# A change to a kernel

A Trainium2 kernel in Tile for eight cores. Each change is traced through the code before it is run; then its result is given, and at the end why.

## The inputs

From the reference program:

~~~python
kernel_name = 'mk_adaln_ffn_d1_seqx_r4_30d875'
~~~

The reference program's inputs, by name, type and shape, before any split over the cores:

~~~text
x: bfloat16 [2, 1024, 256]
cond_1024: bfloat16 [2, 256]
L0_cond_weight: bfloat16 [256, 256]
L0_ffn_router_w: bfloat16 [8, 256]
L0_ffn_router_b: bfloat16 [8]
L0_ffn_lang_w: bfloat16 [4, 256]
L0_ffn_lang_b: bfloat16 [4]
L0_ffn_w1: bfloat16 [8, 256, 1024]
L0_ffn_b1: bfloat16 [8, 1024]
L0_ffn_w2: bfloat16 [8, 1024, 256]
L0_ffn_b2: bfloat16 [8, 256]
~~~

## The kernel

This version passes the check below.

~~~python
from concourse import bass, mybir
from concourse.replica_groups import get_cc_xor_peer_info
P = 128
E = 8
J = 6
C = 16 * J
JG = 2
NG = J // JG
CG = 16 * JG
T = 2
D = 256
KD = 2
H = 1024
M = 8
NL = 4
J0 = 4
PARTS = ((1, 4), (4, 8))
PB = (128, 64)
F32 = mybir.dt.float32
BF = mybir.dt.bfloat16
ALU = mybir.AluOpType
ACTF = mybir.ActivationFunctionType
AX = mybir.AxisListType
ET = mybir.EngineType
ALL = ("core_a", "core_b", "hbm")
def input_shard_spec():
    return {
        "x": (None, ALL, None),
        "L0_ffn_w1": (ALL, None, None),
        "L0_ffn_b1": (ALL, None),
        "L0_ffn_w2": (ALL, None, None),
        "L0_ffn_b2": (ALL, None),
    }
def kernel(tc, ins, outs):
    nc = tc.nc
    out = outs[0]
    x = ins["x"]
    cond = ins["cond_1024"]
    W = ins["L0_cond_weight"]
    rw, rb = ins["L0_ffn_router_w"], ins["L0_ffn_router_b"]
    lw, lb = ins["L0_ffn_lang_w"], ins["L0_ffn_lang_b"]
    w1, b1, w2, b2 = ins["L0_ffn_w1"], ins["L0_ffn_b1"], ins["L0_ffn_w2"], ins["L0_ffn_b2"]
    G = [list(range(8))]
    V, A, PE, PL = nc.vector, nc.scalar, nc.tensor, nc.gpsimd
    with tc.sbuf_pool(name="sb", bufs=1) as sb, tc.psum_pool(name="ps", bufs=1) as ps:
        def st(shape, dt, name):
            return sb.tile(shape, dt, name=name)
        def pa(shape, dt):
            return ps.tile(shape, dt, name="pa", tag="pa", bufs=2)
        def pb(shape, dt):
            return ps.tile(shape, dt, name="pb", tag="pb", bufs=5)
        rx = [st([P, E, KD, CG], BF, f"rx{g}") for g in range(NG)]
        ry = [st([P, JG, D], BF, f"ry{g}") for g in range(NG)]
        ev = [st([P, E, D], BF, f"ev{t}") for t in range(T)]
        shared = [t[:] for t in rx + ry + ev]
        with tc.collective(replica_groups=G, shared_outs=shared, sems=2 * NG + 5) as cc, \
                tc.manual_schedule(engines={ET.PE, ET.DVE, ET.Activation, ET.SP, ET.Pool}):
            sx, sy, so = cc.sems[0:NG], cc.sems[NG:2 * NG], (cc.sems[2 * NG:2 * NG + 2], cc.sems[2 * NG + 2:])
            Wn = st([P, KD, D], BF, "Wn")
            nc.sync.dma_start(out=Wn[:], in_=W.rearrange("(k p) o -> p k o", p=P))
            cn = st([T, D], BF, "cn")
            nc.scalar.dma_start(out=cn[:], in_=cond[:, :])
            xn = st([P, T, D], BF, "xn")
            nc.sync.dma_start(out=xn[:], in_=x.rearrange("b p d -> p b d"))
            Rn = st([12, D], BF, "Rn")
            nc.sync.dma_start(out=Rn[4:12, :], in_=rw[:, :])
            nc.sync.dma_start(out=Rn[0:4, :], in_=lw[:, :])
            eps = st([P, 1], F32, "eps")
            V.memset(eps[:], 1e-8)
            warm = st([P, 1], F32, "warm")
            A.activation(out=warm[:], in_=eps[:], func=ACTF.Sqrt)
            ones = st([P, P], BF, "ones")
            V.memset(ones[:], 1.0)
            nines = st([2, P], BF, "nines")
            V.memset(nines[:], 9.0)
            lp = st([P, T, NL + 1], F32, "lp")
            V.memset(lp[:], 0.0)
            ident = st([P, P], BF, "ident")
            V.memset(ident[:], 0.0)
            PL.affine_select(out=ident[:], in_=ident[:], compare_op=ALU.not_equal, fill=1.0, base=0, pattern=[[-1, P]], channel_multiplier=1)
            brow = st([2, 12], BF, "brow")
            V.memset(brow[:], 0.0)
            tie = st([2, E], F32, "tie")
            PL.iota(tie[:], pattern=[[1, E]], base=0, channel_multiplier=0, allow_small_or_imprecise_dtypes=True)
            V.tensor_scalar(out=brow[:, 4:12], in0=tie[:], scalar1=-(2.0 ** -20), scalar2=None, op0=ALU.mult)
            nc.sync.dma_start(out=brow[0:1, 0:4], in_=lb.rearrange("(o n) -> o n", o=1))
            nc.sync.dma_start(out=brow[0:1, 4:12], in_=rb.rearrange("(o n) -> o n", o=1))
            tri = st([P, P], BF, "tri")
            PL.affine_select(out=tri[:], in_=ones[:], compare_op=ALU.is_ge, fill=0.0, base=0, pattern=[[1, P]], channel_multiplier=-1)
            iot = st([P, C], BF, "iot")
            PL.iota(iot[:], pattern=[[1, C]], base=1, channel_multiplier=0, allow_small_or_imprecise_dtypes=True)
            crow = st([1, E, 16], BF, "crow")
            PL.iota(crow[:], pattern=[[0, E], [1, 16]], base=1, channel_multiplier=0, allow_small_or_imprecise_dtypes=True)
            jrow = st([P, J], F32, "jrow")
            PL.iota(jrow[:], pattern=[[16, J]], base=0, channel_multiplier=0, allow_small_or_imprecise_dtypes=True)
            sel = st([2 * E, 2, E, 16], BF, "sel")
            V.memset(sel[:], 0.0)
            for q in range(2):
                PL.affine_select(out=sel[:, q], in_=sel[:, q], compare_op=ALU.not_equal, fill=1.0, base=-E * q, pattern=[[-1, E], [0, 16]], channel_multiplier=1)
            w1s = st([P, KD, H], BF, "w1s")
            nc.sync.dma_start(out=w1s[:], in_=w1[0].rearrange("(k p) h -> p k h", p=P))
            b1n = st([M, P], BF, "b1n")
            nc.sync.dma_start(out=b1n[:], in_=b1[0].rearrange("(m p) -> m p", p=P))
            w2s = st([P, M, D], BF, "w2s")
            nc.sync.dma_start(out=w2s[:], in_=w2[0].rearrange("(m p) d -> p m d", p=P))
            b2s = st([P, D], BF, "b2s")
            nc.sync.dma_start(out=b2s[:], in_=b2.broadcast_to([P, D]))
            fill_ps = ps.tile([P, P], F32, name="fill", tag="fill", bufs=1)
            def filler(n):
                for _ in range(n):
                    PE.matmul(fill_ps[:], lhsT=ones[:], rhs=ones[:], start=True, stop=True)
            filler(18)
            pc = pa([P, KD, T], BF)
            for k in range(KD):
                PE.transpose(pc[:, k, :], cn[:, k * P:(k + 1) * P], ident[0:T, 0:T])
            csq = st([P, KD, T], BF, "csq")
            A.activation(out=csq[:], in_=pc[:], func=ACTF.Square, scale=1.0 / 16)
            W2q = st([P, KD, D], BF, "W2q")
            V.tensor_tensor(out=W2q[:], in0=Wn[:], in1=Wn[:], op=ALU.mult)
            ys = st([P, KD, T], F32, "ys")
            V.tensor_scalar(out=ys[:], in0=pc[:], scalar1=1.0 / 16, scalar2=None, op0=ALU.mult)
            pWT = [pb([P, D], BF) for k in range(KD)]
            def wt(oc, ic):
                PE.transpose(pWT[oc][:, ic * P:(ic + 1) * P], Wn[:, ic, oc * P:(oc + 1) * P], ident[:])
            wt(0, 0)
            wt(0, 1)
            pd = pb([P, KD, T], F32)
            for oc in range(KD):
                for ic in range(KD):
                    PE.matmul(pd[:, oc, :], lhsT=W2q[:, ic, oc * P:(oc + 1) * P], rhs=csq[:, ic, :], start=ic == 0, stop=ic == KD - 1)
            wt(1, 0)
            wt(1, 1)
            sq = st([P, KD, T], F32, "sq")
            A.activation(out=sq[:], in_=pd[:], func=ACTF.Sqrt, bias=eps[:, 0:1])
            WT = st([P, KD, D], BF, "WT")
            A.copy(out=WT[:, 1], in_=pWT[1][:])
            Wy = st([P, KD, T, D], BF, "Wy")
            for t in range(T):
                for k in range(KD):
                    PL.tensor_scalar(out=Wy[:, k, t, :], in0=Wn[:, k, :], scalar1=ys[:, k, t:t + 1], scalar2=None, op0=ALU.mult)
            ysB = st([P, KD, T, 12], F32, "ysB")
            V.tensor_copy(out=ysB[:, :, :, 0:4], in_=ys[:].unsqueeze(3).broadcast_to([P, KD, T, 4]))
            V.tensor_scalar(out=ysB[:, :, :, 4:12], in0=ys[:].unsqueeze(3).broadcast_to([P, KD, T, 8]), scalar1=10.0, scalar2=None, op0=ALU.mult)
            V.tensor_copy(out=WT[:, 0], in_=pWT[0][:])
            dcol = st([P, KD, T], F32, "dcol")
            V.reciprocal(out=dcol[:], in_=sq[:])
            pxT = pb([P, KD, T, P], BF)
            for t in range(T):
                for k in range(KD):
                    PE.transpose(pxT[:, k, t, :], xn[:, t, k * P:(k + 1) * P], ident[:])
            xT = st([P, KD, T, P], BF, "xT")
            A.copy(out=xT[:], in_=pxT[:])
            A.activation(out=warm[:], in_=xT[:, 0, 0, 0:1], func=ACTF.Exp, scale=0.0)
            pRT = pa([P, KD, 12], BF)
            for k in range(KD):
                PE.transpose(pRT[:, k, :], Rn[:, k * P:(k + 1) * P], ident[0:12, 0:12])
            filler(3)
            RTb = pRT[:].unsqueeze(2).broadcast_to([P, KD, T, 12])
            dcb = dcol[:].unsqueeze(3).broadcast_to([P, KD, T, 12])
            dRh = st([P, KD, T, 12], BF, "dRh")
            V.tensor_tensor(out=dRh[:], in0=RTb, in1=dcb, op=ALU.mult)
            dRf = st([P, KD, T, 12], F32, "dRf")
            V.tensor_tensor(out=dRf[:], in0=RTb, in1=dcb, op=ALU.mult)
            dRl = st([P, KD, T, 12], BF, "dRl")
            V.tensor_tensor(out=dRl[:], in0=dRf[:], in1=dRh[:], op=ALU.subtract)
            dg = st([P, KD, T, P], BF, "dg")
            def diag(t):
                V.tensor_tensor(out=dg[:, :, t], in0=ident[:].unsqueeze(1).broadcast_to([P, KD, P]), in1=dcol[:, :, t:t + 1].broadcast_to([P, KD, P]), op=ALU.mult)
            diag(0)
            pM = pa([P, KD, T, 12], F32)
            for ic in range(KD):
                n = 0
                for part in (dRh, dRl):
                    for oc in range(KD):
                        PE.matmul(pM[:, ic], lhsT=WT[:, oc, ic * P:(ic + 1) * P], rhs=part[:, oc], start=n == 0, stop=n == 3)
                        n += 1
                    if ic == 0 and part is dRh:
                        filler(3)
            Mh = st([P, KD, T, 12], BF, "Mh")
            V.tensor_tensor(out=Mh[:], in0=pM[:], in1=ysB[:], op=ALU.mult)
            Mf = st([P, KD, T, 12], F32, "Mf")
            V.tensor_tensor(out=Mf[:], in0=pM[:], in1=ysB[:], op=ALU.mult)
            Ml = st([P, KD, T, 12], BF, "Ml")
            V.tensor_tensor(out=Ml[:], in0=Mf[:], in1=Mh[:], op=ALU.subtract)
            diag(1)
            pL = pa([P, T, 12], F32)
            PE.matmul(pL[:], lhsT=ones[0:2, :], rhs=brow[:].unsqueeze(1).broadcast_to([2, T, 12]), start=True, stop=False)
            PE.matmul(pL[:, :, 4:12], lhsT=nines[:], rhs=brow[:, 4:12].unsqueeze(1).broadcast_to([2, T, E]), start=False, stop=False)
            filler(1)
            pdr = [pb([P, D], F32) for t in range(T)]
            ph = [pb([P, D], F32) for t in range(T)]
            def d_matmul(t):
                for k in range(KD):
                    PE.matmul(pdr[t][:, k * P:(k + 1) * P], lhsT=ones[:], rhs=dg[:, k, t, :], start=True, stop=True)
            def h0_matmul(t):
                for k in range(KD):
                    PE.matmul(ph[t][:], lhsT=xT[:, k, t, :], rhs=Wy[:, k, t, :], start=k == 0, stop=k == 1)
            def logits(part):
                for t in range(T):
                    for k in range(KD):
                        PE.matmul(pL[:, t, :], lhsT=xT[:, k, t, :], rhs=part[:, k, t, :], start=False, stop=part is Ml and t == 1 and k == 1)
            drow = st([P, T, D], F32, "drow")
            d_matmul(0)
            A.copy(out=drow[:, 0, :], in_=pdr[0][:])
            filler(1)
            logits(Mh)
            filler(2)
            logits(Ml)
            h0_matmul(0)
            filler(8)
            d_matmul(1)
            pmisc = pa([P, 16], F32)
            PE.matmul(pmisc[:, 0:1], lhsT=crow[:].rearrange("p e c -> p (e c)"), rhs=ones[0:1, 0:1], start=True, stop=True)
            PE.matmul(pmisc[:, 8:16], lhsT=b1n[:], rhs=ident[0:M, 0:M], start=True, stop=True)
            h0_matmul(1)
            filler(3)
            h0 = st([P, T, D], BF, "h0")
            def h0_evac(t):
                V.tensor_tensor(out=h0[:, t, :], in0=ph[t][:], in1=drow[:, t, :], op=ALU.mult)
            nmx = st([P, T], F32, "nmx")
            V.tensor_reduce(out=nmx[:], in_=pL[:, :, 0:4], axis=AX.X, op=ALU.max, negate=True)
            for t in range(T):
                A.activation(out=lp[:, t, 0:4], in_=pL[:, t, 0:4], func=ACTF.Exp, bias=nmx[:, t:t + 1])
            A.copy(out=drow[:, 1, :], in_=pdr[1][:])
            misc = st([P, 16], F32, "misc")
            A.copy(out=misc[:, 0:1], in_=pmisc[:, 0:1])
            A.copy(out=misc[:, 8:16], in_=pmisc[:, 8:16])
            cst = st([P, J], F32, "cst")
            PL.tensor_scalar(out=cst[:], in0=jrow[:], scalar1=misc[:, 0:1], scalar2=None, op0=ALU.add)
            h0_evac(0)
            A.activation(out=warm[:], in_=lp[:, 1, 0:1], func=ACTF.Gelu)
            ew = st([P, T, 4], F32, "ew")
            V.tensor_tensor(out=ew[:], in0=lp[:, :, 0:4], in1=lp[:, :, 1:5], op=ALU.add)
            sl = st([P, T], F32, "sl")
            V.tensor_reduce(out=sl[:], in_=lp[:, :, 0:4], axis=AX.X, op=ALU.add)
            rl = st([P, T, E], F32, "rl")
            for t in range(T):
                V.scalar_tensor_tensor(
                    out=rl[:, t, :].rearrange("p (a i) -> p a i", a=2),
                    in0=pL[:, t, 4:12].rearrange("p (a i) -> p a i", a=2), scalar=sl[:, t:t + 1],
                    in1=ew[:, t, :].unsqueeze(1).broadcast_to([P, 2, 4]), op0=ALU.mult, op1=ALU.add)
            mx = st([P, T, 8], F32, "mx")
            for t in range(T):
                V.max(out=mx[:, t, :], in_=rl[:, t, :])
            mask = st([P, T, E], BF, "mask")
            V.tensor_tensor(out=mask[:], in0=rl[:], in1=mx[:, :, 1:2].broadcast_to([P, T, E]), op=ALU.is_ge)
            rs = st([P, T], F32, "rs")
            V.reciprocal(out=rs[:], in_=sl[:])
            h0_evac(1)
            z = st([P, T], F32, "z")
            PL.tensor_tensor(out=z[:].unsqueeze(2), in0=mx[:, :, 0:1], in1=mx[:, :, 1:2], op=ALU.subtract)
            PL.tensor_tensor(out=z[:], in0=z[:], in1=rs[:], op=ALU.mult)
            th = st([P, T], F32, "th")
            A.activation(out=th[:], in_=z[:], func=ACTF.Tanh, scale=0.05)
            hm = st([P, T, E], F32, "hm")
            PL.tensor_scalar(out=hm[:], in0=mask[:], scalar1=0.5, scalar2=None, op0=ALU.mult)
            filler(2)
            pp = pa([P, T, E], F32)
            PE.matmul(pp[:, 0, :], lhsT=tri[:], rhs=mask[:, 0, :], start=True, stop=True)
            PE.matmul(pp[:, 1, :], lhsT=ones[:], rhs=mask[:, 0, :], start=True, stop=False)
            PE.matmul(pp[:, 1, :], lhsT=tri[:], rhs=mask[:, 1, :], start=False, stop=True)
            pos = st([P, T, E, 2], BF, "pos")
            V.tensor_tensor(out=pos[:], in0=pp[:].unsqueeze(3).broadcast_to([P, T, E, 2]), in1=mask[:].unsqueeze(3).broadcast_to([P, T, E, 2]), op=ALU.mult)
            filler(6)
            Dm = [st([P, T, E, CG], BF, f"Dm{g}") for g in range(NG)]
            def tiles(g):
                return range(T) if g * JG < J0 else range(1, T)
            def one_hot(g):
                for t in tiles(g):
                    V.tensor_tensor(
                        out=Dm[g][:, t].rearrange("p e (c r) -> p e c r", r=2),
                        in0=iot[:, g * CG:(g + 1) * CG].rearrange("p (c r) -> p c r", r=2).unsqueeze(1).broadcast_to([P, E, CG // 2, 2]),
                        in1=pos[:, t].unsqueeze(2).broadcast_to([P, E, CG // 2, 2]), op=ALU.is_equal)
            snd = [st([P, E, KD, CG], BF, f"snd{g}") for g in range(NG)]
            pD = {}
            def dispatch(g):
                for k in range(KD):
                    pD[g, k] = pb([P, E, CG], F32)
                for t in tiles(g):
                    for k in range(KD):
                        PE.matmul(pD[g, k][:], lhsT=h0[:, t, k * P:(k + 1) * P], rhs=Dm[g][:, t], start=t == tiles(g)[0], stop=t == 1)
            def send_x(g):
                V.tensor_copy(out=snd[g][:, :, 0, :], in_=pD[g, 0][:])
                A.copy(out=snd[g][:, :, 1, :], in_=pD[g, 1][:])
                n = cc.remote_dma_broadcast_einops(rx[g][:], snd[g][:], remote_sem=sx[g], rearrange="R P S k c -> S P R k c")
                cc.wait_inc(sx[g], n, acquire=[rx[g][:]])
            gm = st([P, T, E], F32, "gm")
            pg = st([P, T, 2 * E], BF, "pg")
            one_hot(0)
            V.tensor_tensor(out=gm[:], in0=rl[:], in1=mx[:, :, 0:1].broadcast_to([P, T, E]), op=ALU.is_ge)
            PL.tensor_tensor(out=gm[:], in0=gm[:], in1=hm[:], op=ALU.subtract)
            PL.tensor_tensor(out=gm[:], in0=gm[:], in1=th[:].unsqueeze(2).broadcast_to([P, T, E]), op=ALU.mult)
            PL.tensor_tensor(out=pg[:, :, E:2 * E], in0=gm[:], in1=hm[:], op=ALU.add)
            A.copy(out=pg[:, :, 0:E], in_=pos[:, :, :, 0])
            dispatch(0)
            one_hot(1)
            dispatch(1)
            send_x(0)
            ppg = pa([2 * E, T, P], BF)
            for t in range(T):
                PE.transpose(ppg[:, t, :], pg[:, t, :], ident[:])
            one_hot(2)
            dispatch(2)
            send_x(1)
            pgT = st([2 * E, T, P], BF, "pgT")
            posB = st([P, T, P], BF, "posB")
            gateB = st([P, T, P], BF, "gateB")
            St = st([P, J, T, P], BF, "St")
            A.copy(out=pgT[:], in_=ppg[:])
            send_x(2)
            filler(4)
            ppb = [pa([P, T, P], F32) for q in range(2)]
            for q in range(2):
                PE.matmul(ppb[q][:], lhsT=sel[:, q].rearrange("p e c -> p (e c)"), rhs=pgT[:], start=True, stop=True)
            V.tensor_copy(out=posB[:], in_=ppb[0][:])
            V.tensor_copy(out=gateB[:], in_=ppb[1][:])
            def smat(j):
                t0 = 0 if j < J0 else 1
                V.scalar_tensor_tensor(out=St[:, j, t0:], in0=posB[:, t0:], scalar=cst[:, j:j + 1], in1=gateB[:, t0:], op0=ALU.is_equal, op1=ALU.mult)
            h1 = [st([P, M, JG, E, 16], BF, f"h1{g}") for g in range(NG)]
            y = [st([P, JG, D], BF, f"y{g}") for g in range(NG)]
            def mm1(g, m):
                p1 = pb([P, E, CG], F32)
                for k in range(KD):
                    PE.matmul(p1[:], lhsT=w1s[:, k, m * P:(m + 1) * P], rhs=rx[g][:, :, k, :], start=k == 0, stop=k == 1)
                A.activation(out=h1[g][:, m].rearrange("p j s c -> p s j c"), in_=p1[:].rearrange("p s (j c) -> p s j c", c=16), func=ACTF.Gelu, bias=misc[:, 8 + m:9 + m])
            def mm2(g, j):
                p2 = pb([P, D], F32)
                for m in range(M):
                    PE.matmul(p2[:], lhsT=h1[g][:, m, j], rhs=w2s[:, m, :], start=m == 0, stop=m == M - 1)
                V.tensor_tensor(out=y[g][:, j, :], in0=p2[:], in1=b2s[:], op=ALU.add)
            def send_y(g):
                n = cc.remote_dma_broadcast_einops(ry[g][:], y[g][:], remote_sem=sy[g], rearrange="R (S c) j d -> S (R c) j d")
                cc.wait_inc(sy[g], n, acquire=[ry[g][:]])
            osb = [st([P, D], BF, f"osb{t}") for t in range(T)]
            tiles_last = (J0 // JG - 1, NG - 1)
            def combine(po, t, g, c0, c1):
                for j in range(JG):
                    PE.matmul(po[:], lhsT=St[:, g * JG + j, t, :], rhs=ry[g][:, j, c0:c1], start=t == 0 and g == j == 0, stop=g == tiles_last[t] and j == JG - 1)
            def store(eng, t, p0, a, b):
                eng.dma_start(out=out[t, a * P:b * P, :].rearrange("(r p) d -> p r d", p=P)[p0:p0 + PB[t]], in_=ev[t][p0:p0 + PB[t], a:b, :])
            def send_o(t):
                n = PB[t]
                for arm in tc.SwitchCoreId([ET.Pool, ET.SP, ET.Activation], n=512):
                    rank = arm.logical % E
                    peers = [get_cc_xor_peer_info(arm.logical - rank + r, r, node_id_4=arm.node_id_4) for r in range(1, E)]
                    if rank:
                        to = peers[rank - 1]
                        q = [q for q, (a, b) in enumerate(PARTS) if a <= rank < b][0]
                        cc.remote_dma(ev[t][0:n, rank, :], osb[t][0:n, :], remote_sem=so[t][q], pid=to.peer_pid, routing_id=to.peer_routing_id, dma_engine_mask=to.peer_dma_mask)
                    if n < P:
                        inc = cc.remote_dma_broadcast_einops(ev[t][n:, :, :], osb[t][n:, :], remote_sem=so[t][-1], repeat="R P d -> S P R d")
                    if rank == 0:
                        nc.sync.dma_start(out=out[t, 0:n, :], in_=osb[t][0:n, :])
                        for q, (a, b) in enumerate(PARTS):
                            cc.wait_inc(so[t][q], sum(p.peer_dma_mask.bit_count() for p in peers[a - 1:b - 1]), acquire=[ev[t][0:n, a:b, :]])
                            store(nc.scalar if t and q else nc.sync, t, 0, a, b)
                    if n < P:
                        cc.wait_inc(so[t][-1], inc, acquire=[ev[t][n:, :, :]])
                        if rank == 0:
                            store(nc.sync, t, n, 0, E)
            for m in range(8):
                mm1(0, m)
            for m in range(3):
                mm1(1, m)
            mm2(0, 0)
            smat(0)
            smat(1)
            for m in range(3, 6):
                mm1(1, m)
            mm2(0, 1)
            send_y(0)
            smat(2)
            smat(3)
            for m in range(6, 8):
                mm1(1, m)
            mm1(2, 0)
            mm2(1, 0)
            mm1(2, 1)
            mm1(2, 2)
            mm1(2, 3)
            mm2(1, 1)
            send_y(1)
            smat(4)
            smat(5)
            for m in range(4, 8):
                mm1(2, m)
            po = pa([P, D], F32)
            combine(po, 0, 0, 0, D)
            combine(po, 0, 1, 0, D)
            V.tensor_tensor(out=osb[0][:], in0=po[:], in1=xn[:, 0, :], op=ALU.add)
            send_o(0)
            mm2(2, 0)
            mm2(2, 1)
            send_y(2)
            half = [pb([P, P], F32) for c in range(2)]
            for c in range(2):
                PE.matmul(half[c][:], lhsT=ident[:], rhs=xn[:, 1, c * P:(c + 1) * P], start=True, stop=False)
                for g in range(NG - 1):
                    combine(half[c], 1, g, c * P, (c + 1) * P)
            for c in range(2):
                combine(half[c], 1, NG - 1, c * P, (c + 1) * P)
            V.tensor_copy(out=osb[1][:, 0:P], in_=half[0][:])
            A.copy(out=osb[1][:, P:], in_=half[1][:])
            send_o(1)
~~~

## The check

Each version is built for the chip and then run in the instruction-level simulator with its race detector on. The run must end, and the outputs must be finite and agree with the reference within bounds. A version can fail by a data race, a semaphore race, a deadlock, NaN or inf, wrong values, a read of memory that it has not written, or a refusal by the build. The simulator fills memory that was never written with NaN and refuses most reads of bytes that still belong to an earlier tile. Tile gives a tile its slot at its first write; tiles of one tag take their slots in the order in which the code first writes them, while other ready work may be reordered; a deadlock over slots is found when the kernel is built. The race detector takes semaphore waits and drains, with what follows from them, as order. Queue order serves between TensorE's matmuls and transposes, except in the row-tile case below; on another engine it does not order a compute instruction's write after an earlier compute instruction's read, whatever the distance. It also counts as data races, when nothing orders them, two engines on one PSUM bank and 32-partition quadrant, reads included; two matmuls from different row tiles of one tiling mode into one bank and quadrant; and two Pool instructions in which different Q7 cores both read or both write the same 16 partitions, the cores being counted from each operand's start partition. A wait on an engine's compute instruction covers its earlier compute instructions. Most reads of SBUF or PSUM bytes last written under another tensor's name are refused, padding included.

## Change 1, to the kernel above

~~~diff
--- before.py
+++ after.py
@@ -324,11 +324,15 @@
                 for k in range(KD):
                     PE.matmul(p1[:], lhsT=w1s[:, k, m * P:(m + 1) * P], rhs=rx[g][:, :, k, :], start=k == 0, stop=k == 1)
                 A.activation(out=h1[g][:, m].rearrange("p j s c -> p s j c"), in_=p1[:].rearrange("p s (j c) -> p s j c", c=16), func=ACTF.Gelu, bias=misc[:, 8 + m:9 + m])
+            def mm2_part(g, j, p2, m0, m1):
+                p2 = pb([P, D], F32) if p2 is None else p2
+                for m in range(m0, m1):
+                    PE.matmul(p2[:], lhsT=h1[g][:, m, j], rhs=w2s[:, m, :], start=m == 0, stop=m == M - 1)
+                if m1 == M:
+                    V.tensor_tensor(out=y[g][:, j, :], in0=p2[:], in1=b2s[:], op=ALU.add)
+                return p2
             def mm2(g, j):
-                p2 = pb([P, D], F32)
-                for m in range(M):
-                    PE.matmul(p2[:], lhsT=h1[g][:, m, j], rhs=w2s[:, m, :], start=m == 0, stop=m == M - 1)
-                V.tensor_tensor(out=y[g][:, j, :], in0=p2[:], in1=b2s[:], op=ALU.add)
+                mm2_part(g, j, None, 0, M)
             def send_y(g):
                 n = cc.remote_dma_broadcast_einops(ry[g][:], y[g][:], remote_sem=sy[g], rearrange="R (S c) j d -> S (R c) j d")
                 cc.wait_inc(sy[g], n, acquire=[ry[g][:]])
@@ -348,15 +352,15 @@
                         to = peers[rank - 1]
                         q = [q for q, (a, b) in enumerate(PARTS) if a <= rank < b][0]
                         cc.remote_dma(ev[t][0:n, rank, :], osb[t][0:n, :], remote_sem=so[t][q], pid=to.peer_pid, routing_id=to.peer_routing_id, dma_engine_mask=to.peer_dma_mask)
-                    if n < P:
-                        inc = cc.remote_dma_broadcast_einops(ev[t][n:, :, :], osb[t][n:, :], remote_sem=so[t][-1], repeat="R P d -> S P R d")
+                    if n < P and rank:
+                        cc.remote_dma_broadcast_einops(ev[t][n:, :, :], osb[t][n:, :], remote_sem=so[t][-1], repeat="R P d -> S P R d")
                     if rank == 0:
                         nc.sync.dma_start(out=out[t, 0:n, :], in_=osb[t][0:n, :])
                         for q, (a, b) in enumerate(PARTS):
                             cc.wait_inc(so[t][q], sum(p.peer_dma_mask.bit_count() for p in peers[a - 1:b - 1]), acquire=[ev[t][0:n, a:b, :]])
                             store(nc.scalar if t and q else nc.sync, t, 0, a, b)
                     if n < P:
-                        cc.wait_inc(so[t][-1], inc, acquire=[ev[t][n:, :, :]])
+                        cc.wait_inc(so[t][-1], 2 * (E - 1), acquire=[ev[t][n:, :, :]])
                         if rank == 0:
                             store(nc.sync, t, n, 0, E)
             for m in range(8):
@@ -375,22 +379,21 @@
             for m in range(6, 8):
                 mm1(1, m)
             mm1(2, 0)
+            mm1(2, 1)
             mm2(1, 0)
-            mm1(2, 1)
-            mm1(2, 2)
-            mm1(2, 3)
             mm2(1, 1)
             send_y(1)
             smat(4)
             smat(5)
-            for m in range(4, 8):
+            for m in range(2, 8):
                 mm1(2, m)
+            p2 = mm2_part(2, 0, None, 0, 2)
             po = pa([P, D], F32)
             combine(po, 0, 0, 0, D)
             combine(po, 0, 1, 0, D)
             V.tensor_tensor(out=osb[0][:], in0=po[:], in1=xn[:, 0, :], op=ALU.add)
             send_o(0)
-            mm2(2, 0)
+            mm2_part(2, 0, p2, 2, M)
             mm2(2, 1)
             send_y(2)
             half = [pb([P, P], F32) for c in range(2)]
~~~

### Trace

1. The diff, hunk by hunk.
 a. `mm2_part(g, j, p2, m0, m1)` is new. It takes one `pb` tile [128,256] F32 (1 KiB per partition, one bank) or continues a given one, reads `h1[g]` and `w2s`, and writes `y[g]` only when `m1 == M`. `mm2` now calls it with 0..8.
 b. `send_o`: the broadcast into `ev[t][n:, :, :]` on `so[t][-1]` now runs only for `n < P and rank`. Its returned count is dropped.
 c. `send_o`: the wait on `so[t][-1]` takes `2 * (E - 1)` = 14 instead of `inc`.
 d. Order: `mm1(2, 1)` comes before `mm2(1, 0)`; `mm1(2, 2)` and `mm1(2, 3)` move after `send_y(1)`, into `range(2, 8)`.
 e. `p2 = mm2_part(2, 0, None, 0, 2)` precedes `po`; `mm2_part(2, 0, p2, 2, M)` follows `send_o(0)`.

2. Hunk a, whole calls. `mm2(g, j)` passes None, so `pb([P, D], F32)` is taken and m runs 0..7. `start` is true at m=0, `stop` at m=7, and the add follows because `m1 == M`. This is the earlier instruction sequence. The add has one PSUM operand (`p2`) and one SBUF operand (`b2s`), and writes SBUF, which is legal on VectorE. Closed.

3. Hunk e, the split group. First part: m=0 with `start=True`, m=1 with neither flag. Second part: m=2..6 with neither, m=7 with `stop=True`, then the add. Can another group clear its `has_written` bits in between? The Trainium skill, on PSUM, states that a first matmul clears the bits of the whole 2 KiB bank over the quadrants written. Between the parts, TensorE writes only `po`, a `pa` tile. Two live tiles never share a bank, so the bits of `p2` stand and m=2 accumulates. Closed.

4. Operands of the split. m=0 and m=1 read `h1[2][:, 0, 0]` and `h1[2][:, 1, 0]`, written by the activations of `mm1(2, 0)` and `mm1(2, 1)`. Both are traced earlier, as are m=2..7 in `range(2, 8)`. So every slice has its writer before its reader, under the same name. Closed.

5. Slots. Does holding `p2` across `send_o(0)` starve `pb`, which has 5 slots? First-write order near the end is `mm1(2,2)`..`mm1(2,7)`, `p2` of (2,0), `p2` of (2,1), `half[0]`, `half[1]`. The six `p1` tiles are each released by their Gelu, which waits on nothing later. After them at most four tiles are live: two `p2` and two `half`. Four fit five slots, and `p2` is released by an add that needs no later `pb` tile. `po` takes a `pa` slot, whose earlier users `ppb` were read by the copies into `posB` and `gateB`. PSUM stays at 2 + 5 + 1 = 8 banks. No slot cycle.

6. Hunk d. `mm2(1, 0)` and `mm2(1, 1)` need `h1[1]` at m=0..7. Those come from `range(3)`, `range(3, 6)` and `range(6, 8)`, all traced before `mm1(2, 0)`. `mm1(2, 0)` and `mm1(2, 1)` need `rx[2]`, sent by `send_x(2)` before any expert work on every rank. `send_y(1)` still follows both adds, and `y[1]` covers j=0 and j=1. No rank waits for something that a peer sends only after waiting on it. Closed.

7. Hunk c, the count. For t=0, `n = PB[0]` = 128, so neither changed branch runs. For t=1, n = 64. Senders are ranks 1..7, and each destination is reached by all seven, itself included when its rank is not zero. A wait of 14 is met if each sender gives two increments per destination. The expression that fixes increments per sender for a broadcast lies inside `remote_dma_broadcast_einops`, which is not printed. The factor 2 over `E - 1` senders agrees with the dropped sender, but the printed lines do not prove it. The wait is left as possibly right.

8. Hunk b, the destination slots. In `send_x`, `rearrange="R P S k c -> S P R k c"` sends the part for expert S on rank R to slot R of `rx` on rank S. So the left R is the sender, and on the right it indexes the slot. In `send_o`, `repeat="R P d -> S P R d"` copies the sender's `osb[t][n:, :]` to every S, into slot R of `ev[t][n:, :, :]`. With all eight ranks sending, slots 0..7 filled. Now ranks 1..7 send: rank 1 fills slot 1, rank 4 slot 4, rank 7 slot 7. Slot 0 would have come from rank 0.

9. Does another line write `ev[1][64:128, 0, :]` on rank 0? The unicast is `cc.remote_dma(ev[t][0:n, rank, :], ...)` under `if rank`, so it touches partitions 0..63 and slots 1..7 only. `ev[t]` is allocated by `st` with its own name and has no memset. The `acquire=[ev[t][n:, :, :]]` on the wait names the bytes but moves no data into them. Nothing writes that block.

10. Who reads it? After the wait, rank 0 runs `store(nc.sync, t, n, 0, E)`. With t=1, p0=64, a=0 and b=8, its source is `ev[1][64:128, 0:8, :]`, slot 0 included, and its destination is rows 64..127 of all eight 128-row blocks of `out[1]`. Could rank 0's rows come instead from `nc.sync.dma_start(out=out[t, 0:n, :], in_=osb[t][0:n, :])`? With n=64 that covers rows 0..63 only. So rows 64..127 of `out[1]` are taken from slot 0: 64 partitions × 256 BF16 values that were never written.

11. Contrast with the unicast half. There the stores run over `PARTS` = (1, 4) and (4, 8), skipping slot 0, and rank 0's own rows come from `osb`. The upper half lost its slot-0 sender, yet its store still begins at 0. The suspicion stands. Ranks 1..7 also leave slot 0 empty, but they do not store `ev`.

12. Weighing. The compute reordering and split accumulation close on slots, bits and writers. The wait of 14 is plausible but depends on unseen code; a mismatch there would hang before the store. Certain on every schedule is rank 0's store reading `ev[1][64:128, 0, :]` without any writer. That memory holds the simulator's NaN, so if the read itself were not refused, NaN would reach `out`. The forecast is a read of memory never written, with NaN in the output as the second form.

Verdict before the run: it reads memory that it has not written, or goes out of bounds (chance of passing: 3 in 100).

### Result

The version read memory that it had not written, or went out of bounds.

~~~text
concourse.bass_interp.WorkerFailure: Worker process crashed during simulation: 1 (exit code 1)
Worker 1 raised RuntimeError: Attempt to read data for sbuf tensor ev1_107 (id: 13) accessed memory that's partially uninitialized
~~~

## Trying a fix

Steps 9 and 10 found it: `ev1_107` is `ev[1]`, read by `store(nc.sync, t, n, 0, E)` with slot 0 unwritten. No printed line ties worker 1 to a rank. Rank 0's rows 64..127 need `osb[1]` as source, and the store must start at slot 1, as `PARTS` does.

~~~diff
--- before.py
+++ after.py
@@ -356,5 +356,5 @@
                         cc.remote_dma_broadcast_einops(ev[t][n:, :, :], osb[t][n:, :], remote_sem=so[t][-1], repeat="R P d -> S P R d")
                     if rank == 0:
-                        nc.sync.dma_start(out=out[t, 0:n, :], in_=osb[t][0:n, :])
+                        nc.sync.dma_start(out=out[t, 0:P, :], in_=osb[t][:])
                         for q, (a, b) in enumerate(PARTS):
                             cc.wait_inc(so[t][q], sum(p.peer_dma_mask.bit_count() for p in peers[a - 1:b - 1]), acquire=[ev[t][0:n, a:b, :]])
@@ -363,5 +363,5 @@
                         cc.wait_inc(so[t][-1], 2 * (E - 1), acquire=[ev[t][n:, :, :]])
                         if rank == 0:
-                            store(nc.sync, t, n, 0, E)
+                            store(nc.sync, t, n, 1, E)
             for m in range(8):
                 mm1(0, m)
~~~

Rank 0's own 128 rows now come from `osb`, and the upper store reads only slots 1..7, each filled by its sender. Together with the lower stores they cover all 1024 rows of `out[1]` once. A pushing broadcast adds 2 per sender, so seven senders give the awaited 14. The remaining risk is a fault hidden behind the read, in the split accumulation or in the senders' conditional broadcast; steps 3 to 5 make the first unlikely. Chance of passing: 88 in 100.

The patched version passed the check.

The run confirms that the unwritten block was the only fault that this check found; the patched version was not run on a chip. The patch cures it: the store starts at slot 1, and `osb[1]` supplies rank 0's rows 64..127. It gives up no part of the change. Restoring rank 0's broadcast would also fill slot 0, but would undo that hunk. No run tested the reordering, the split accumulation or the count of 14 alone.

## Why change 1 failed

The rule that decides the case is the check's: a store from SBUF may not take bytes that nothing wrote. That slot 0 has no writer is in the code. In the kernel that passed first, rank 0 broadcast too, and its own push filled slot 0; that push was the block's only writer, and the store that begins there waited for a count that included it.

On a chip (not run) stale SBUF bytes would go to rows 64..127 of the first block of `out[1]`, so the result would be harmed.

The trace in hindsight. Steps 8 to 10 decided it. Step 12 is false in "a mismatch there would hang before the store": only a count above what arrives would hang, and a wait of 14 with 16 arriving would not. There is no mismatch in any case: a push adds 2 per sender to each receiver, and 7 senders give 14. That resolves step 7, which left the count open because the helper's increment is not printed; the patched version keeps `2 * (E - 1)`. It also keeps the reordering and split accumulation of steps 2 to 6, and it passes.

To carry over. When one rank is dropped from a broadcast whose slot index is the sender's rank, check that every later read of the receive buffer either skips that rank's slot or finds it filled by another write, and that any of its data the output needs arrives another way, besides lowering the awaited count.
